# A change to a kernel

A Trainium2 kernel in Tile for eight cores. Each change is traced through the code before it is run; then its result is given, and at the end why.

## The inputs

From the reference program:

~~~python
kernel_name = 'mk_seq_postln_d1_jaxref_r8_c85992'
~~~

The reference program's inputs, by name, type and shape, before any split over the cores:

~~~text
L0_attn_h: bfloat16 [4, 1024, 128]
L0_attn_ln_w: bfloat16 [2, 128]
L0_attn_ln_b: bfloat16 [2, 128]
L0_attn_Wk: bfloat16 [2, 128, 128]
L0_attn_Wv: bfloat16 [2, 128, 128]
L0_attn_Wr: bfloat16 [2, 128, 128]
L0_attn_Wo: bfloat16 [2, 128, 128]
L0_ffn_router_w: bfloat16 [128, 8]
L0_ffn_router_b: bfloat16 [8]
L0_ffn_w_c_fc: bfloat16 [8, 128, 512]
L0_ffn_b_c_fc: bfloat16 [8, 1, 512]
L0_ffn_w_gate: bfloat16 [8, 128, 512]
L0_ffn_b_gate: bfloat16 [8, 1, 512]
L0_ffn_w_c_proj: bfloat16 [8, 512, 128]
L0_ffn_b_c_proj: bfloat16 [8, 1, 128]
~~~

## The kernel

This version passes the check below. Parts that the changes do not touch are left out, as marked.

~~~python
import numpy as np
import concourse.bass as bass
import concourse.tile as tile
from concourse import mybir
from concourse.replica_groups import get_cc_xor_peer_info
F32 = mybir.dt.float32
F16 = mybir.dt.float16
BF16 = mybir.dt.bfloat16
ALU = mybir.AluOpType
ACTF = mybir.ActivationFunctionType
AX = mybir.AxisListType
ENG = mybir.EngineType
NE = 4
CAP = 307
CP = 308
SP_ = 384
D = 128
CH = 256
NCH = 2
NT = 8
def input_shard_spec():
    batch = ("core_a", "core_b")
    return {
        "L0_attn_h": (batch, "hbm", None),
        "L0_ffn_w_c_fc": ("hbm", None, None),
        "L0_ffn_b_c_fc": ("hbm", None, None),
        "L0_ffn_w_gate": ("hbm", None, None),
        "L0_ffn_b_gate": ("hbm", None, None),
        "L0_ffn_w_c_proj": ("hbm", None, None),
        "L0_ffn_b_c_proj": ("hbm", None, None),
    }
class Env:
    pass
def kernel(tc, ins, outs):
# ... lines 35 to 37 left out
    with (
        tc.sbuf_pool(name="const", bufs=1) as cp,
        tc.sbuf_pool(name="work", bufs=3) as wp,
        tc.tile_pool(name="dram", bufs=1, space=bass.MemoryType.DRAM) as dp,
    ):
        g.cp, g.wp, g.dp = cp, wp, dp
# ... lines 44 to 47 left out
            with tc.psum_pool(name="ps2", bufs=1, reuse_waits="tile") as pp:
                _moe(tc, nc, cc, g, pp)
def _load(tc, nc, ins, g):
    cp = g.cp
    nc.scalar.preload_act_table_set("silu_and_others")
    hb = g.hb = cp.tile([128, NCH, 2, D], BF16, name="hb")
    hsrc = ins["L0_attn_h"][0].rearrange("(c p j) d -> p c j d", c=NCH, p=128)
    nc.sync.dma_start(out=hb[:], in_=hsrc)
    w_raw = g.w_raw = cp.tile([128, 4, 2, D], BF16, name="w_raw")
    def wload(eng, k, nm):
        eng.dma_start(out=w_raw[:, k], in_=ins[nm].rearrange("l e d -> e l d"))
    vec = g.vec = cp.tile([4, D], BF16, name="vec")
    fvec = g.fvec = cp.tile([32, D], BF16, name="fvec")
    wload(nc.scalar, 1, "L0_attn_Wv")
    wload(nc.sync, 0, "L0_attn_Wk")
    nc.sync.dma_start(out=vec[0:2], in_=ins["L0_attn_ln_w"][:, :])
    wload(nc.scalar, 2, "L0_attn_Wr")
    nc.sync.dma_start(out=vec[2:4], in_=ins["L0_attn_ln_b"][:, :])
    wload(nc.sync, 3, "L0_attn_Wo")
    nc.sync.dma_start(out=fvec[0:16], in_=ins["L0_ffn_b_c_fc"].rearrange("e o (t p) -> (e o t) p", p=128))
    nc.sync.dma_start(out=fvec[16:32], in_=ins["L0_ffn_b_gate"].rearrange("e o (t p) -> (e o t) p", p=128))
    rw = cp.tile([128, 8], BF16, name="rw")
    rb = g.rb = cp.tile([128, 8], BF16, name="rb")
    nc.sync.dma_start(out=rw[:], in_=ins["L0_ffn_router_w"][:, :])
    nc.sync.dma_start(out=rb[:], in_=ins["L0_ffn_router_b"][:].partition_broadcast(128))
    pid_s = nc.sync.partition_id()
    h4 = (pid_s % 2) * 4
    rwl = g.rwl = cp.tile([128, 2, NE], BF16, name="rwl")
    rbl = g.rbl = cp.tile([128, 2, NE], BF16, name="rbl")
    wfc = g.wfc = cp.tile([128, NE, 512], BF16, name="wfc")
    wga = g.wga = cp.tile([128, NE, 512], BF16, name="wga")
    wpr = g.wpr = cp.tile([128, NE, 4, D], BF16, name="wpr")
    nc.sync.dma_start(out=wga[:], in_=ins["L0_ffn_w_gate"].rearrange("e c h -> c e h"))
    nc.sync.dma_start(out=wfc[:], in_=ins["L0_ffn_w_c_fc"].rearrange("e c h -> c e h"))
    nc.sync.dma_start(out=wpr[:], in_=ins["L0_ffn_w_c_proj"].rearrange("e (t p) c -> p e t c", p=128))
    for k, o4 in enumerate((h4, 4 - h4)):
        nc.sync.dma_start(out=rwl[:, k], in_=ins["L0_ffn_router_w"][:, bass.ds(o4, 4)])
        nc.sync.dma_start(out=rbl[:, k], in_=ins["L0_ffn_router_b"][bass.ds(o4, 4)].partition_broadcast(128))
    bpr = g.bpr = cp.tile([128, NE, D], BF16, name="bpr")
    pin = g.pin = tc.keep_in_program_order
    g.carry = [cp.tile([128, 1], F32, name="carry%d" % l) for l in range(2)]
    for l in range(2):
        nc.gpsimd.memset(g.carry[l][:], 0.0)
    identf = g.identf = cp.tile([128, 128], F32, name="identf")
    nc.gpsimd.memset(identf[:], 0.0)
    nc.gpsimd.affine_select(out=identf[:], in_=identf[:], compare_op=ALU.not_equal, fill=1.0, base=0,
                            pattern=[[-1, 128]], channel_multiplier=1)
    identb = g.identb = cp.tile([128, 128], BF16, name="identb")
    nc.gpsimd.memset(identb[:], 0.0)
    nc.gpsimd.affine_select(out=identb[:], in_=identb[:], compare_op=ALU.not_equal, fill=1.0, base=0,
                            pattern=[[-1, 128]], channel_multiplier=1)
    zf = g.zf = cp.tile([128, 512], BF16, name="zf")
    g.zf_ins = pin(nc.vector.memset(zf[:], 0.0))
    mhalf = g.mhalf = cp.tile([128, 2], F32, name="mhalf")
    pin(nc.vector.memset(mhalf[:], -0.5))
    decay = g.decay = cp.tile([128, CH], F32, name="decay")
    pin(nc.vector.memset(decay[:], 0.95))
    zero = g.zero = cp.tile([128, CH], F32, name="zero")
    pin(nc.vector.memset(zero[:], 0.0))
    dk = g.dk = cp.tile([128, 2 * CH], F32, name="dk")
    for c in range(2):
        pin(nc.vector.tensor_tensor_scan(dk[:, c * CH:(c + 1) * CH], decay[:], zero[:],
                                         dk[:, c * CH - 1:c * CH] if c else 1.0, ALU.mult, ALU.add))
    identh = g.identh = cp.tile([128, 128], F16, name="identh")
    nc.gpsimd.tensor_copy(identh[:], identf[:])
    nc.gpsimd.memset(bpr[:], 0.0)
    ones = g.ones = cp.tile([128, 128], BF16, name="ones")
    lows = g.lows = cp.tile([128, 128], BF16, name="lows")
    sel4 = g.sel4 = cp.tile([128, NE, 128], BF16, name="sel4")
    rsel = g.rsel = cp.tile([128, 3, 128], BF16, name="rsel")
    nc.gpsimd.memset(ones[:], 1.0)
    nc.gpsimd.memset(lows[:], 0.0)
    g.lgp = cp.tile([128, NT, 8], F32, name="lgp")
    g.x1r = cp.tile([128, 4, D], BF16, name="x1r")
    g.recv1 = cp.tile([128, 2, 2 * D], BF16, name="recv1")
    g.recv2 = [cp.tile([128, 8, 2 * D], BF16, name="recv2_%d" % c) for c in range(2)]
    g.shared = [g.carry[0][:], g.carry[1][:], g.lgp[:], g.x1r[:], g.recv1[:], g.recv2[0][:], g.recv2[1][:]]
    nc.sync.dma_start(out=bpr[0:1], in_=ins["L0_ffn_b_c_proj"].rearrange("e o c -> o e c"))
    g.rw = rw
def _weights(tc, nc, g, psT, psW, pin, fill):
    cp, identb, w_raw = g.cp, g.identb, g.w_raw
    wT = g.wT = cp.tile([128, 3, 2, D], BF16, name="wT")
    woT = g.woT = cp.tile([128, 2, D], F32, name="woT")
    cols = g.cols = cp.tile([128, 4], F32, name="cols")
    colb = cp.tile([128, 2], BF16, name="colb")
    cb = g.cb = cp.tile([128, 6], F32, name="cb")
    pw = psW("pw", (128, 1024), BF16)
    for k in (1, 0, 2):
        for l in range(2):
            nc.tensor.transpose(pw[:, (k * 2 + l) * 128:(k * 2 + l + 1) * 128], w_raw[:, k, l], identb[:])
    pwv = pw[:, 0:768].rearrange("p (k l d) -> p k l d", k=3, l=2)
    pin(nc.vector.tensor_copy(wT[:, :, 0], pwv[:, :, 0]))
    g.w1_copy = lambda: nc.scalar.activation(wT[:, :, 1], pwv[:, :, 1], ACTF.Copy)
    pv = g.pv
    nc.tensor.transpose(pv[:, 0:4], g.vec[:], identb[0:4, 0:4])
    pin(nc.vector.tensor_copy(cols[:], pv[:, 0:4]))
    pin(nc.vector.tensor_copy(colb[:], pv[:, 2:4]))
    po = psW("pwo", (128, 1024), BF16)
    for l in range(2):
        nc.tensor.transpose(po[:, l * 128:(l + 1) * 128], w_raw[:, 3, l], identb[:])
    g.wo_copy = lambda: nc.scalar.activation(woT[:], po[:, 0:256].rearrange("p (l d) -> p l d", l=2), ACTF.Copy)
    pc = psT("pc")
    def bias_cols(l):
        for k in range(3):
            nc.tensor.matmul(pc[:, l * 3 + k:l * 3 + k + 1], lhsT=wT[:, k, l], rhs=colb[:, l:l + 1], start=True, stop=True)
        for k, f in enumerate((1.0, 0.025, 0.5)):
            pin(nc.vector.tensor_scalar(cb[:, k * 2 + l:k * 2 + l + 1], pc[:, l * 3 + k:l * 3 + k + 1], f, None, ALU.mult))
    g.bias_cols = bias_cols
def _late_consts(tc, nc, g):
    cp, lows, sel4, rsel = g.cp, g.lows, g.sel4, g.rsel
    P = nc.gpsimd
    P.memset(sel4[:], 0.0)
    P.memset(rsel[:], 0.0)
    P.affine_select(out=lows[:], in_=lows[:], compare_op=ALU.is_gt, fill=-1.0, base=0, pattern=[[1, 128]],
                    channel_multiplier=-1)
    iot = g.iot = cp.tile([128, CP], F16, name="iot")
    P.iota(iot[:], pattern=[[1, CP]], base=0, channel_multiplier=0, allow_small_or_imprecise_dtypes=True)
    for e in range(NE):
        row = 50 if e % 2 == 0 else 114
        P.affine_select(out=sel4[:, e, e:e + 1], in_=sel4[:, e, e:e + 1], compare_op=ALU.not_equal, fill=1.0, base=-row,
                        pattern=[[0, 1]], channel_multiplier=1)
    sidx = g.sidx = cp.tile([128, 5], F32, name="sidx")
    P.iota(sidx[:, 0:3], pattern=[[128, 3]], base=0, channel_multiplier=1, allow_small_or_imprecise_dtypes=True)
    P.iota(sidx[:, 3:5], pattern=[[128, 2]], base=64, channel_multiplier=1, allow_small_or_imprecise_dtypes=True)
    P.iota(sidx[64:128, 2:3], pattern=[[0, 1]], base=0, channel_multiplier=1, allow_small_or_imprecise_dtypes=True)
    rmask = g.rmask = cp.tile([128, NE, 8], BF16, name="rmask")
    P.memset(rmask[:], 1.0)
    P.memset(rmask[:, :, 0:1], 0.0)
    P.memset(rsel[0:1, 0], 1.0)
    P.memset(rsel[0:1, 1, 0:64], 1.0)
    P.memset(rsel[0:1, 2, 64:128], 1.0)
    g.a = []
    for e in range(NE):
        a = cp.tile([128, 4, SP_], BF16, name="a%d" % e)
        if e % 2:
            P.memset(a[:, :, 0:64], 0.0)
            P.memset(a[:, :, 64 + CAP:SP_], 0.0)
        else:
            P.memset(a[:, :, CAP:SP_], 0.0)
        g.a.append(a)
def _gate_consts(tc, nc, g):
    cp, P = g.cp, nc.gpsimd
    low = -1e30
    msk = cp.tile([128, 2, 2, 5, 8], F32, name="msk")
# ... lines 192 to 194 left out
        for pr in range(2):
# ... lines 196 to 199 left out
    gc = g.gc = cp.tile([128, 2, 2, 5, 8], F32, name="gc")
    rb = g.rbl[:].rearrange("p k e -> p (k e)").unsqueeze(1).to_broadcast([128, 20, 8])
    P.tensor_tensor(gc[:].rearrange("p v q t e -> p (v q t) e"), msk[:].rearrange("p v q t e -> p (v q t) e"), rb, ALU.add)
    gT16 = g.gT16 = cp.tile([128, 2, 512], F16, name="gT16")
    P.memset(gT16[:], 0.0)
def _ln_stats(tc, nc, wp, srcs, g, bufs=4, fills=(0, 0, 0)):
    n = len(srcs)
    st = wp.tile([128, n, 6], F32, name="st", bufs=bufs)
    mv = wp.tile([128, n, 2], F32, name="mv", bufs=bufs)
    ve = wp.tile([128, n], F32, name="ve", bufs=bufs)
    rs = wp.tile([128, n], F32, name="rs", bufs=bufs)
    nm = wp.tile([128, n], F32, name="nm", bufs=bufs)
    pin = tc.keep_in_program_order
    for i in range(n):
        k = pin(nc.vector.bn_stats(st[:, i], srcs[i]))
    if fills[0]:
        g.fill(k, fills[0])
    for i in range(n):
        pin(nc.vector.bn_aggr(mv[:, i], st[:, i]))
    k = pin(nc.vector.tensor_scalar(ve[:], mv[:, :, 1], 1e-5, None, ALU.add))
    if fills[1]:
        g.fill(k, fills[1])
    nc.gpsimd.tensor_tensor(rs[:], ve[:], g.mhalf[:], ALU.pow)
    def finish():
        k = finish.nm = pin(nc.vector.scalar_tensor_tensor(nm[:], mv[:, :, 0], -1.0, rs[:], ALU.mult, ALU.mult))
        if fills[2]:
            g.fill(k, fills[2])
        return rs, nm
    finish.rs, finish.ve = rs, k
    return finish
def _mix(tc, nc, cc, g, pp):
    cp, wp = g.cp, g.wp
    hb, identf, identb, decay, dk = g.hb, g.identf, g.identb, g.decay, g.dk
    def psT(name, shape=(128, 512), dt=F32):
        return pp.tile(list(shape), dt, name=name, tag="T", bufs=3)
    def psK(name, shape=(128, 512), dt=F32):
        return pp.tile(list(shape), dt, name=name, tag="K", bufs=2)
    def psW(name, shape=(128, 512), dt=F32):
        return pp.tile(list(shape), dt, name=name, tag="W", bufs=2)
    pin = g.pin
    F = pp.tile([128, 512], F32, name="F", tag="F", bufs=1)
    def fill(after, n):
        for _ in range(n):
            m = nc.tensor.matmul(F[:], lhsT=g.zf[:, 0:128], rhs=g.zf[:], start=True, stop=True)
            tc.add_manual_dep(m.ins, after.ins.name, mybir.DependencyInfo(mybir.DependencyClass.Sync,
                                                                         mybir.DependencyReason.DATA), reason="fill")
            pin(m)
    g.fill = fill
    fill(g.zf_ins, 10)
    x1f = g.x1f = cp.tile([128, 4, D], F32, name="x1f")
    x1b = g.x1b = cp.tile([128, 4, D], BF16, name="x1b")
    X1 = [None] * NCH
    V = nc.vector
    def stats(l, c):
        src = hb[:, c] if l == 0 else X1[c]
        return _ln_stats(tc, nc, wp, [src[:, j] for j in range(2)], g, fills=(2, 1, 0) if l else (0, 0, 0))
    def normed(l, c, fin):
        src = hb[:, c] if l == 0 else X1[c]
        rs, nm = fin()
        xn = wp.tile([128, 2, D], F32, name="xn")
        nc.scalar.activation(xn[:, 0], src[:, 0], ACTF.Identity, bias=nm[:, 0:1], scale=rs[:, 0:1])
        pin(V.tensor_scalar(xn[:, 1], src[:, 1], rs[:, 1:2], nm[:, 1:2], ALU.mult, ALU.add))
        pt = psT("pt")
        ptv = pt[:, 0:CH].rearrange("d (p j) -> d j p", j=2)
        for j in range(2):
            nc.tensor.transpose(ptv[:, j], xn[:, j], identf[:])
        return pt
    def kvr(l, c, pt):
        hi = wp.tile([128, CH], F16, name="hi")
        lo = wp.tile([128, CH], F16, name="lo")
# ... lines 270 to 272 left out
        dst = [pk[:, 0:CH], pk[:, CH:2 * CH], pt[:, CH:2 * CH]]
# ... lines 274 to 277 left out
        nc.tensor.matmul(dst[2], lhsT=wT[:, 2, l], rhs=hi[:], start=True, stop=False, skip_group_check=True)
        nc.tensor.matmul(dst[2], lhsT=wT[:, 2, l], rhs=lo[:], start=False, stop=True, skip_group_check=True)
        return dst
    def value(l, pv):
        vs = wp.tile([128, CH], F32, name="vs")
        pin(nc.scalar.activation(vs[:], pv, ACTF.Identity, bias=cb[:, 2 + l:3 + l], scale=0.025))
        return vs
    def gate(l, c, pr):
        tn = wp.tile([128, CH], F32, name="tn")
        pin(nc.scalar.activation(tn[:], pr, ACTF.Tanh, bias=cb[:, 4 + l:5 + l], scale=0.5))
        th = wp.tile([128, CH], F32, name="th")
        pin(nc.scalar.activation(th[:], tn[:], ACTF.Copy, bias=1.0))
        q = wp.tile([128, CH], F32, name="q", bufs=4)
        nc.gpsimd.tensor_tensor(q[:], th[:], dk[:, c * CH:(c + 1) * CH], ALU.mult)
        return th, q
    def prod(l, k, vs):
        kv = wp.tile([128, CH], F32, name="kv")
        g.last = pin(V.scalar_tensor_tensor(kv[:], k, cb[:, l:l + 1], vs[:], ALU.add, ALU.mult))
        return kv
    def scan(kv, S_prev):
        S = wp.tile([128, CH], F32, name="S", bufs=4)
        init = 0.0 if S_prev is None else S_prev[:, CH - 1:CH]
        g.last = pin(V.tensor_tensor_scan(S[:], decay[:, 0:CH], kv[:], init, ALU.mult, ALU.add))
        return S
    def gated(th, S):
        y0 = wp.tile([128, CH], F32, name="y0", bufs=4)
        g.last = pin(V.tensor_tensor(y0[:], th[:], S[:], ALU.mult))
        return y0
    def back(l, c, y0, q):
        y = wp.tile([128, CH], F32, name="y")
        pin(V.scalar_tensor_tensor(y[:], q[:], g.carry[l][:], y0[:], ALU.mult, ALU.add))
        yv = y[:].rearrange("e (p j) -> e j p", j=2)
        W = psW("W")
# ... lines 311 to 314 left out
        x = wp.tile([128, 2, D], F32, name="x", tag="x%d" % l, bufs=3)
# ... lines 316 to 318 left out
    def carry(l, S):
        for arm in tc.SwitchCoreId([ENG.Pool]):
            r = arm.logical % 8
            peer = get_cc_xor_peer_info(arm.logical, 1, node_id_4=arm.node_id_4)
            if r % 2 == 0:
                cc.remote_dma(g.carry[l][:], S[:, CH - 1:CH], remote_sem=cc.sems[l], pid=peer.peer_pid,
                              routing_id=peer.peer_routing_id, dma_engine_mask=peer.peer_dma_mask)
            else:
                cc.wait_inc(cc.sems[l], bin(peer.peer_dma_mask).count("1"), acquire=[g.carry[l][:]])
    g.pv = psT("pv", (128, 1024), BF16)
    fin = [stats(0, c) for c in range(NCH)]
    for l in range(2):
        pt = [normed(l, c, fin[c]) for c in range(NCH)]
# ... lines 332 to 356 left out
        W = [back(l, c, *yq[c]) for c in range(NCH)]
# ... lines 358 to 363 left out
    fcols = g.fcols = cp.tile([128, 32], F32, name="fcols")
# ... lines 365 to 369 left out
    rwc = cp.tile([128, 8], F32, name="rwc")
    sw = cp.tile([128, 8], F32, name="sw")
# ... lines 372 to 379 left out
    for c in range(NCH):
        x = W[c][0]
        pt = psT("pt1")
        for j in range(2):
            nc.tensor.transpose(pt[:, j * 128:(j + 1) * 128], x[:, j], identf[:])
        xT = wp.tile([128, 2, D], F32, name="xT")
# ... lines 386 to 400 left out
    def swap(sem, pairs, acquire):
        for arm in tc.SwitchCoreId([ENG.Pool]):
            peer = get_cc_xor_peer_info(arm.logical, 1, node_id_4=arm.node_id_4)
            dst, src = pairs(arm.logical % 2)
            cc.remote_dma(dst, src, remote_sem=sem, pid=peer.peer_pid, routing_id=peer.peer_routing_id,
                          dma_engine_mask=peer.peer_dma_mask)
            cc.wait_inc(sem, bin(peer.peer_dma_mask).count("1"), acquire=acquire)
    def own(h):
        v = g.lgp[:, 4 * h:4 * h + 4].rearrange("p i e -> p (i e)")
        return v, v
# ... lines 411 to 416 left out
def _moe(tc, nc, cc, g, pp):
    cp, wp, dp = g.cp, g.wp, g.dp
    lgp, identh, x1f, fcols = g.lgp, g.identh, g.x1f, g.fcols
    x1b = [g.x1r[:, i] for i in range(4)] + [g.x1b[:, i] for i in range(4)]
    def psA(name, shape=(128, 512), dt=F32):
        return pp.tile(list(shape), dt, name=name, tag="A", bufs=3)
    def psB(name, shape=(128, 512), dt=F32):
        return pp.tile(list(shape), dt, name=name, tag="B", bufs=3)
    O = [pp.tile([128, 4, D], F32, name="O%d" % h, tag="O%d" % h, bufs=1) for h in range(2)]
    def fill(after, n):
        for _ in range(n):
            m = nc.tensor.matmul(O[0][:], lhsT=g.zf[:, 0:128], rhs=g.zf[:], start=True, stop=False, skip_group_check=True)
            tc.add_manual_dep(m.ins, after.ins.name, mybir.DependencyInfo(mybir.DependencyClass.Sync,
                                                                         mybir.DependencyReason.DATA), reason="fill")
            pin(m)
    pin = g.pin
    V = nc.vector
    def small(shape, name, dt=F32):
        return cp.tile([128, *shape], dt, name=name)
# ... lines 436 to 445 left out
    for h in range(1, 2):
        pin(nc.tensor.matmul(O[h][:], lhsT=g.zf[:, 0:128], rhs=g.hb[:], start=True, stop=False, skip_group_check=True))
    nc.vector.tensor_tensor(oh1[:], lgp[:], bc(m1[:]), ALU.is_equal)
    nc.vector.scalar_tensor_tensor(lg2[:], oh1[:], -1e30, lgp[:], ALU.mult, ALU.add)
    nc.vector.tensor_tensor(oh[:, 0], lgp[:, :, bass.ds(hv4, NE)], bc4(m1[:]), ALU.is_equal)
    nc.vector.tensor_reduce(m2[:], lg2[:], AX.X, ALU.max)
    nc.vector.tensor_tensor(oh[:, 1], lg2[:, :, bass.ds(hv4, NE)], bc4(m2[:]), ALU.is_equal)
    psb = small([NE, 8], "psb", BF16)
    ohq = oh[:].rearrange("p k (c j) e -> p (k c) j e", j=2)
    nc.vector.tensor_tensor(psb[:].rearrange("p e q -> p q e"), ohq[:, :, 0], ohq[:, :, 1], ALU.add)
    pi = small([NE, 8], "pi", BF16)
    nc.vector.tensor_tensor_scan(pi[:].rearrange("p e q -> p (e q)"), g.rmask[:].rearrange("p e q -> p (e q)"),
                                 psb[:].rearrange("p e q -> p (e q)"), 0.0, ALU.mult, ALU.add)
    pb = psB("pbase")
    pin(nc.tensor.matmul(pb[:, 0:32], lhsT=g.lows[:], rhs=psb[:].rearrange("p e q -> p (e q)"), start=True, stop=False))
    nc.tensor.matmul(pb[:, 0:32], lhsT=g.ones[:], rhs=pi[:].rearrange("p e q -> p (e q)"), start=False, stop=True)
    cm = small([8, 2, NE], "cm")
    base = pb[:, 0:32].rearrange("p (e q) -> p q e", q=8)
    ohv = ohq
    k = nc.vector.scalar_tensor_tensor(cm[:, :, 0], base, 1.0, ohv[:, :, 0], ALU.add, ALU.mult)
    b2 = small([8, NE], "b2")
    nc.vector.scalar_tensor_tensor(b2[:], base, 1.0, ohv[:, :, 0], ALU.add, ALU.add)
    nc.vector.tensor_tensor(cm[:, :, 1], b2[:], ohv[:, :, 1], ALU.mult)
    fill(k, 4)
    posd = small([NT, NE], "posd")
    cmg = cm[:].rearrange("p (k c) j e -> p k (c j) e", k=2)
    for s in range(2):
        w = bass.ds(4 - hv4 if s == 0 else hv4, 4)
        nc.vector.scalar_tensor_tensor(posd[:, 4 * s:4 * s + 4], cmg[:, 0, w], -1.0, cmg[:, 1, w], ALU.add, ALU.add)
    pg = small([NE, NT], "pg", F16)
    nc.vector.tensor_copy(pg[:].rearrange("p e i -> p i e"), posd[:])
    drow = dp.tile([2, NE, 2, 512], F16, name="drow")
    def rows(q, src):
        pt = psB("prow", (32, 1024), F16)
        nc.tensor.transpose(pt[:, 0:128], src[:].rearrange("p e i -> p (e i)"), identh[:])
        sb = cp.tile([32, 128], F16, name="row%d" % q)
        pin(nc.scalar.activation(sb[:], pt[:, 0:128], ACTF.Copy))
        nc.sync.dma_start(out=drow[q].rearrange("e h (i p) -> (e h i) p", p=128), in_=sb[:])
    pos = cp.tile([128, NE, 2, 512], F16, name="pos")
    def positions():
        rows(0, pg)
        for pr in range(2):
            src = drow[0, 2 * pr:2 * pr + 2].rearrange("e h t -> e (h t)")
            nc.sync.dma_start(out=pos[:, 2 * pr:2 * pr + 2].rearrange("p e s t -> p e (s t)"), in_=src.partition_broadcast(128))
    gT = cp.tile([128, 2, 512], BF16, name="gT")
    dm = small([NT], "dm")
    pth = small([NT], "pth")
    p12 = small([2, NT], "p12")
    g12 = small([2, NT, NE], "g12")
    gbf = small([NT, NE], "gbf")
    gov = small([NE, NT], "gov", F16)
    def over_a():
        pin(V.tensor_tensor(dm[:], m1[:], m2[:], ALU.subtract))
        pin(nc.scalar.activation(pth[:], dm[:], ACTF.Tanh, scale=0.5))
    def over_b():
        pin(V.tensor_scalar(p12[:, 0], pth[:], 0.5, 0.5, ALU.mult, ALU.add))
        pin(V.tensor_scalar(p12[:, 1], pth[:], -0.5, 0.5, ALU.mult, ALU.add))
    def over_c():
        pin(V.tensor_tensor(g12[:].rearrange("p k i e -> p (k i) e"), oh[:].rearrange("p k i e -> p (k i) e"),
                            p12[:].rearrange("p k i -> p (k i)").unsqueeze(2).to_broadcast([128, 2 * NT, NE]), ALU.mult))
    def over_d():
        for s in range(2):
            w = bass.ds(4 - hv4 if s == 0 else hv4, 4)
            pin(V.tensor_tensor(gbf[:, 4 * s:4 * s + 4], g12[:, 0, w], g12[:, 1, w], ALU.add))
    def over_e():
        pin(V.scalar_tensor_tensor(gov[:].rearrange("p e i -> p i e"), posd[:], float(CAP) - 0.5, gbf[:], ALU.is_gt, ALU.mult))
        rows(1, gov)
        nc.sync.dma_start(out=g.gT16[0:4], in_=drow[1])
        nc.gpsimd.tensor_copy(gT[:], g.gT16[:])
    Sm = cp.tile([128, NE, NT, CP], BF16, name="Sm")
    xd = cp.tile([128, NE, SP_], BF16, name="xd")
    P = cp.tile([128, 2, 5, 2, 512], BF16, name="P")
    gs = cp.tile([128, 2, 5], F32, name="gs")
    for e in range(NE):
        if e % 2:
            nc.gpsimd.memset(xd[:, e, 0:64], 0.0)
            nc.gpsimd.memset(xd[:, e, 64 + CAP:SP_], 0.0)
        else:
            nc.gpsimd.memset(xd[:, e, CAP:SP_], 0.0)
    def onehot(e, i, eng=None):
        x = (eng or V).tensor_scalar(Sm[:, e, i], g.iot[:], posd[:, i, e:e + 1], None, ALU.is_equal)
        if eng is None:
            pin(x)
    acc = {}
    def dispatch(e, i):
        if i == 0:
            acc[e] = psB("acc")
        nc.tensor.matmul(acc[e][:, 0:CAP], lhsT=x1b[i], rhs=Sm[:, e, i, 0:CAP], start=(i == 0), stop=(i == NT - 1))
    def dispatched(e):
        off = 64 * (e % 2)
        pin(nc.scalar.activation(xd[:, e, off:off + CAP], acc[e][:, 0:CAP], ACTF.Copy))
    us = {}
    def hidden(n):
        e, t = divmod(n, 4)
        off = 64 * (e % 2)
        pga = psA("pga")
        ph = psA("ph")
        nc.tensor.matmul(pga[:, 0:CAP], lhsT=g.wga[:, e, t * 128:(t + 1) * 128], rhs=xd[:, e, off:off + CAP], start=True, stop=True)
        nc.tensor.matmul(ph[:, 0:CAP], lhsT=g.wfc[:, e, t * 128:(t + 1) * 128], rhs=xd[:, e, off:off + CAP], start=True, stop=True)
        gsb = wp.tile([128, CP], F32, name="gsb")
        pin(nc.scalar.activation(gsb[:, 0:CAP], pga[:, 0:CAP], ACTF.Identity, bias=fcols[:, 16 + n:17 + n]))
        u = us[n] = wp.tile([128, CP], F32, name="u")
        pin(V.scalar_tensor_tensor(u[:, 0:CAP], ph[:, 0:CAP], fcols[:, n:n + 1], gsb[:, 0:CAP], ALU.add, ALU.mult))
    def silu(n):
        e, t = divmod(n, 4)
        off = 64 * (e % 2)
        pin(nc.scalar.activation(g.a[e][:, t, off:off + CAP], us[n][:, 0:CAP], ACTF.Silu))
    sg = {}
    def gates_a(pr):
        pgs = psB("pgs")
        parts = (((0, 0),), ((0, 1),), ((0, 2), (1, 0)), ((1, 1),), ((1, 2),))
        for ti, part in enumerate(parts):
            for n, (eo, ch) in enumerate(part):
                nc.tensor.matmul(pgs[:, ti * 8:ti * 8 + 8], lhsT=xd[:, 2 * pr + eo, ch * 128:(ch + 1) * 128],
                                 rhs=g.rwl[:].rearrange("p k e -> p (k e)"), start=(n == 0), stop=(n == len(part) - 1))
        zb = wp.tile([128, 2, 5, 8], F32, name="zb")
        pin(V.tensor_tensor(zb[:].rearrange("p v t e -> p v (t e)"), pgs[:, 0:40].unsqueeze(1).to_broadcast([128, 2, 40]),
                            g.gc[:, :, pr].rearrange("p v t e -> p v (t e)"), ALU.add))
        sg[pr] = zb
    def gates_b(pr):
        mx = wp.tile([128, 2, 5], F32, name="mx")
        pin(V.tensor_reduce(mx[:], sg[pr][:], AX.X, ALU.max))
        sg[pr] = mx
    def gates_c(pr):
        df = wp.tile([128, 5], F32, name="df")
        pin(V.tensor_tensor(df[:], sg[pr][:, 0], sg[pr][:, 1], ALU.subtract))
        tg = wp.tile([128, 5], F32, name="tg")
        pin(nc.scalar.activation(tg[:], df[:], ACTF.Tanh, scale=0.5))
        sg[pr] = tg
    def gates_d(pr):
        pin(V.tensor_scalar(gs[:, pr], sg[pr][:], 0.5, 0.5, ALU.mult, ALU.add))
    prow = ((0, 0, 128, 0), (1, 0, 128, 0), (2, 0, 64, 0), (2, 64, 128, 1), (3, 0, 128, 1), (4, 0, 128, 1))
    def pbuild(pr, k, eng=None):
        ti, r0, r1, eo = prow[k]
        x = (eng or V).tensor_scalar(P[r0:r1, pr, ti], pos[r0:r1, 2 * pr + eo], g.sidx[r0:r1, ti:ti + 1],
                                     gs[r0:r1, pr, ti:ti + 1], ALU.is_equal, ALU.mult)
        if eng is None:
            pin(x)
    v = lambda p, i: p[:, i * 128:(i + 1) * 128]
    o = [cp.tile([128, 5, D], BF16, name="o%d" % pr) for pr in range(2)]
    po = {}
    def project(e, t):
        pr, odd = divmod(e, 2)
        if not odd and t == 0:
            po[pr] = (psB("po1"), psB("po2"))
        po1, po2 = po[pr]
        tiles = ((v(po2, 0), 2, False), (v(po2, 1), 0, False), (v(po2, 2), 0, False)) if odd else \
            ((v(po1, 0), 0, True), (v(po1, 1), 0, False), (v(po2, 0), 1, True))
        if t == 0:
            for dst, sel, fresh in tiles:
                pin(nc.tensor.matmul(dst, lhsT=g.rsel[:, sel], rhs=g.bpr[:, e], start=fresh, stop=False, skip_group_check=True))
        for n, (dst, sel, fresh) in enumerate(tiles):
            nc.tensor.matmul(dst, lhsT=g.a[e][:, t, n * 128:(n + 1) * 128], rhs=g.wpr[:, e, t], start=False,
                             stop=(t == 3), skip_group_check=True)
    def projected(e):
        pr, odd = divmod(e, 2)
        po1, po2 = po[pr]
        if odd:
            pin(nc.scalar.activation(o[pr][:, 2:5], po2[:, 0:384].rearrange("p (c d) -> p c d", c=3), ACTF.Copy))
        else:
            pin(nc.scalar.activation(o[pr][:, 0:2], po1[:, 0:256].rearrange("p (c d) -> p c d", c=2), ACTF.Copy))
    def combine(pr, tiles, halves=(0, 1)):
        for s in halves:
            for i in range(4):
                for ti in tiles:
                    nc.tensor.matmul(O[s][:, i], lhsT=P[:, pr, ti, s, i * 128:(i + 1) * 128], rhs=o[pr][:, ti], start=False,
                                     stop=False, skip_group_check=True)
    for i in range(NT):
        onehot(3, i, nc.gpsimd)
    for i in range(NT):
        onehot(0, i)
        dispatch(0, i)
        if i == 0:
            pin(V.tensor_copy(pg[:].rearrange("p e i -> p i e"), posd[:]))
            positions()
    for i in range(NT):
        onehot(1, i)
    dispatched(0)
    for n in range(16):
        hidden(n)
        if n:
            silu(n - 1)
        if n == 0:
            for i in range(NT):
                dispatch(1, i)
        if n < 4:
            for i in (2 * n, 2 * n + 1):
                onehot(2, i)
                dispatch(2, i)
        if n == 1:
            dispatched(1)
        if n == 3:
            gates_a(0)
            over_a()
        if n == 4:
            gates_b(0)
            over_b()
        if n == 5:
            gates_c(0)
            over_c()
        if n == 6:
            dispatched(2)
            gates_d(0)
            over_d()
            pbuild(0, 0)
            pbuild(0, 4, nc.gpsimd)
            pbuild(0, 5, nc.gpsimd)
        if 5 <= n < 9:
            dispatch(3, 2 * (n - 5))
            dispatch(3, 2 * (n - 5) + 1)
        if n in (7, 8, 9):
            pbuild(0, n - 6)
        if 5 <= n < 9:
            project(0, n - 5)
        if n == 9:
            dispatched(3)
            projected(0)
            over_e()
            project(1, 0)
            project(1, 1)
        if n == 10:
            gates_a(1)
            project(1, 2)
            project(1, 3)
            combine(0, (0, 1))
        if n == 11:
            projected(1)
            gates_b(1)
            gates_c(1)
        if n == 12:
            gates_d(1)
            pbuild(1, 4, nc.gpsimd)
            pbuild(1, 5, nc.gpsimd)
            pbuild(1, 0)
        if n == 13:
            pbuild(1, 1)
            combine(0, (2, 3, 4))
            for t in range(4):
                project(2, t)
        if n == 14:
            pbuild(1, 2)
        if n == 15:
            projected(2)
            pbuild(1, 3)
            combine(1, (0, 1))
            for t in range(3):
                project(3, t)
    silu(15)
    project(3, 3)
    projected(3)
    p8 = psB("p8")
    for e in range(NE):
        nc.tensor.matmul(p8[:, 0:D], lhsT=g.sel4[:, e], rhs=o[e // 2][:, 2 if e % 2 == 0 else 4], start=(e == 0),
                         stop=(e == NE - 1))
    r8 = cp.tile([128, D], BF16, name="r8")
    nc.scalar.activation(r8[:], p8[:, 0:D], ACTF.Copy)
    for s in range(2):
        combine(1, (2, 3, 4), (s,))
        for i in range(4):
            nc.tensor.matmul(O[s][:, i], lhsT=gT[:, s, i * 128:(i + 1) * 128], rhs=r8[:], start=False, stop=True,
                             skip_group_check=True)
    pb16 = cp.tile([128, 512], BF16, name="pb16")
    Of = [O[h][:].rearrange("p i d -> p (i d)") for h in range(2)]
    nc.scalar.activation(pb16[:], Of[0], ACTF.Copy)
    x1h = x1f[:].rearrange("p i d -> p (i d)")
    t1 = cp.tile([128, 2, 256], F32, name="t1")
    for c in range(2):
        nc.vector.tensor_tensor(t1[:, c], Of[1][:, c * 256:(c + 1) * 256], x1h[:, c * 256:(c + 1) * 256], ALU.add)
    s1 = cc.sems[4]
    for arm in tc.SwitchCoreId([ENG.Pool]):
        peer = get_cc_xor_peer_info(arm.logical, 1, node_id_4=arm.node_id_4)
        cc.remote_dma(g.recv1[:].rearrange("p c f -> p (c f)"), pb16[:], remote_sem=s1, pid=peer.peer_pid,
                      routing_id=peer.peer_routing_id, dma_engine_mask=peer.peer_dma_mask)
        cc.wait_inc(s1, bin(peer.peer_dma_mask).count("1"), acquire=[g.recv1[:]])
    of = g.out.rearrange("b (h c p j) d -> c p (b h) (j d)", h=2, c=2, p=128)
    yo = [cp.tile([128, 2, D], BF16, name="yo%d" % c) for c in range(2)]
    zs, fin = [], []
    for c in range(2):
        z = cp.tile([128, 2, D], F32, name="z%d" % c)
        tc.keep_in_program_order(nc.vector.tensor_tensor(z[:].rearrange("p j d -> p (j d)"), t1[:, c], g.recv1[:, c], ALU.add))
        fin.append(_ln_stats(tc, nc, wp, [z[:, j] for j in range(2)], g))
        zs.append(z)
    for c in range(2):
        rs, nm = fin[c]()
        nc.scalar.activation(yo[c][:, 0], zs[c][:, 0], ACTF.Identity, bias=nm[:, 0:1], scale=rs[:, 0:1])
        nc.vector.tensor_scalar(yo[c][:, 1], zs[c][:, 1], rs[:, 1:2], nm[:, 1:2], ALU.mult, ALU.add)
    for c in range(2):
        for arm in tc.SwitchCoreId([ENG.Pool, ENG.SP, ENG.Activation]):
            r = arm.logical % 8
            tot = 0
            if r:
                peer = get_cc_xor_peer_info(arm.logical, r, node_id_4=arm.node_id_4)
                cc.remote_dma(g.recv2[c][:, r], yo[c][:].rearrange("p j d -> p (j d)"), remote_sem=cc.sems[5 + c],
                              pid=peer.peer_pid, routing_id=peer.peer_routing_id, dma_engine_mask=peer.peer_dma_mask)
            else:
                nc.scalar.dma_start(out=of[c, :, 0], in_=yo[c][:].rearrange("p j d -> p (j d)"))
                for q in range(1, 8):
# ... lines 743 to 747 left out
~~~

## The check

Each version is built for the chip and then run in the instruction-level simulator with its race detector on. The run must end, and the outputs must be finite and agree with the reference within bounds. A version can fail by a data race, a semaphore race, a deadlock, NaN or inf, wrong values, a read of memory that it has not written, or a refusal by the build. The simulator fills memory that was never written with NaN and refuses most reads of bytes that still belong to an earlier tile. Tile gives a tile its slot at its first write; tiles of one tag take their slots in the order in which the code first writes them, while other ready work may be reordered; a deadlock over slots is found when the kernel is built.

## Change 1, to the kernel above

~~~diff
--- before.py
+++ after.py
@@ -83,7 +83,8 @@
     for k, o4 in enumerate((h4, 4 - h4)):
         nc.sync.dma_start(out=rwl[:, k], in_=ins["L0_ffn_router_w"][:, bass.ds(o4, 4)])
         nc.sync.dma_start(out=rbl[:, k], in_=ins["L0_ffn_router_b"][bass.ds(o4, 4)].partition_broadcast(128))
-    bpr = g.bpr = cp.tile([128, NE, D], BF16, name="bpr")
+    bpr = g.bpr = cp.tile([128, D], BF16, name="bpr")
+    gT = g.gT = cp.tile([128, 2, 512], BF16, name="gT")
     pin = g.pin = tc.keep_in_program_order
     g.carry = [cp.tile([128, 1], F32, name="carry%d" % l) for l in range(2)]
     for l in range(2):
@@ -114,7 +115,6 @@
     ones = g.ones = cp.tile([128, 128], BF16, name="ones")
     lows = g.lows = cp.tile([128, 128], BF16, name="lows")
     sel4 = g.sel4 = cp.tile([128, NE, 128], BF16, name="sel4")
-    rsel = g.rsel = cp.tile([128, 3, 128], BF16, name="rsel")
     nc.gpsimd.memset(ones[:], 1.0)
     nc.gpsimd.memset(lows[:], 0.0)
     g.lgp = cp.tile([128, NT, 8], F32, name="lgp")
@@ -122,7 +122,7 @@
     g.recv1 = cp.tile([128, 2, 2 * D], BF16, name="recv1")
     g.recv2 = [cp.tile([128, 8, 2 * D], BF16, name="recv2_%d" % c) for c in range(2)]
     g.shared = [g.carry[0][:], g.carry[1][:], g.lgp[:], g.x1r[:], g.recv1[:], g.recv2[0][:], g.recv2[1][:]]
-    nc.sync.dma_start(out=bpr[0:1], in_=ins["L0_ffn_b_c_proj"].rearrange("e o c -> o e c"))
+    nc.sync.dma_start(out=bpr[4:8], in_=ins["L0_ffn_b_c_proj"].rearrange("e o c -> (e o) c"))
     g.rw = rw
 def _weights(tc, nc, g, psT, psW, pin, fill):
     cp, identb, w_raw = g.cp, g.identb, g.w_raw
@@ -154,10 +154,9 @@
             pin(nc.vector.tensor_scalar(cb[:, k * 2 + l:k * 2 + l + 1], pc[:, l * 3 + k:l * 3 + k + 1], f, None, ALU.mult))
     g.bias_cols = bias_cols
 def _late_consts(tc, nc, g):
-    cp, lows, sel4, rsel = g.cp, g.lows, g.sel4, g.rsel
+    cp, lows, sel4 = g.cp, g.lows, g.sel4
     P = nc.gpsimd
     P.memset(sel4[:], 0.0)
-    P.memset(rsel[:], 0.0)
     P.affine_select(out=lows[:], in_=lows[:], compare_op=ALU.is_gt, fill=-1.0, base=0, pattern=[[1, 128]],
                     channel_multiplier=-1)
     iot = g.iot = cp.tile([128, CP], F16, name="iot")
@@ -170,12 +169,13 @@
     P.iota(sidx[:, 0:3], pattern=[[128, 3]], base=0, channel_multiplier=1, allow_small_or_imprecise_dtypes=True)
     P.iota(sidx[:, 3:5], pattern=[[128, 2]], base=64, channel_multiplier=1, allow_small_or_imprecise_dtypes=True)
     P.iota(sidx[64:128, 2:3], pattern=[[0, 1]], base=0, channel_multiplier=1, allow_small_or_imprecise_dtypes=True)
+    P.affine_select(out=sidx[0:64, 2:3], in_=sidx[0:64, 2:3], compare_op=ALU.is_gt, fill=-7.0, base=CAP - 256,
+                    pattern=[[0, 1]], channel_multiplier=-1)
+    P.affine_select(out=sidx[:, 4:5], in_=sidx[:, 4:5], compare_op=ALU.is_gt, fill=-7.0, base=CAP - 192,
+                    pattern=[[0, 1]], channel_multiplier=-1)
     rmask = g.rmask = cp.tile([128, NE, 8], BF16, name="rmask")
     P.memset(rmask[:], 1.0)
     P.memset(rmask[:, :, 0:1], 0.0)
-    P.memset(rsel[0:1, 0], 1.0)
-    P.memset(rsel[0:1, 1, 0:64], 1.0)
-    P.memset(rsel[0:1, 2, 64:128], 1.0)
     g.a = []
     for e in range(NE):
         a = cp.tile([128, 4, SP_], BF16, name="a%d" % e)
@@ -200,8 +200,7 @@
     gc = g.gc = cp.tile([128, 2, 2, 5, 8], F32, name="gc")
     rb = g.rbl[:].rearrange("p k e -> p (k e)").unsqueeze(1).to_broadcast([128, 20, 8])
     P.tensor_tensor(gc[:].rearrange("p v q t e -> p (v q t) e"), msk[:].rearrange("p v q t e -> p (v q t) e"), rb, ALU.add)
-    gT16 = g.gT16 = cp.tile([128, 2, 512], F16, name="gT16")
-    P.memset(gT16[:], 0.0)
+    P.memset(g.gT[:], 0.0)
 def _ln_stats(tc, nc, wp, srcs, g, bufs=4, fills=(0, 0, 0)):
     n = len(srcs)
     st = wp.tile([128, n, 6], F32, name="st", bufs=bufs)
@@ -474,26 +473,26 @@
         nc.vector.scalar_tensor_tensor(posd[:, 4 * s:4 * s + 4], cmg[:, 0, w], -1.0, cmg[:, 1, w], ALU.add, ALU.add)
     pg = small([NE, NT], "pg", F16)
     nc.vector.tensor_copy(pg[:].rearrange("p e i -> p i e"), posd[:])
-    drow = dp.tile([2, NE, 2, 512], F16, name="drow")
-    def rows(q, src):
-        pt = psB("prow", (32, 1024), F16)
-        nc.tensor.transpose(pt[:, 0:128], src[:].rearrange("p e i -> p (e i)"), identh[:])
-        sb = cp.tile([32, 128], F16, name="row%d" % q)
+    drow = dp.tile([NE, 2, 512], F16, name="drow")
+    grow = dp.tile([2, NE, 2, 512], BF16, name="grow")
+    def rows(dst, src, ident, n, dt, name):
+        pt = psB("prow", (n, 1024), dt)
+        pin(nc.tensor.transpose(pt[:, 0:128], src, ident))
+        sb = cp.tile([n, 128], dt, name=name)
         pin(nc.scalar.activation(sb[:], pt[:, 0:128], ACTF.Copy))
-        nc.sync.dma_start(out=drow[q].rearrange("e h (i p) -> (e h i) p", p=128), in_=sb[:])
+        nc.sync.dma_start(out=dst, in_=sb[:])
     pos = cp.tile([128, NE, 2, 512], F16, name="pos")
     def positions():
-        rows(0, pg)
+        rows(drow.rearrange("e h (i p) -> (e h i) p", p=128), pg[:].rearrange("p e i -> p (e i)"), identh[:], 32, F16, "prw")
         for pr in range(2):
-            src = drow[0, 2 * pr:2 * pr + 2].rearrange("e h t -> e (h t)")
+            src = drow[2 * pr:2 * pr + 2].rearrange("e h t -> e (h t)")
             nc.sync.dma_start(out=pos[:, 2 * pr:2 * pr + 2].rearrange("p e s t -> p e (s t)"), in_=src.partition_broadcast(128))
-    gT = cp.tile([128, 2, 512], BF16, name="gT")
+    gT = g.gT
     dm = small([NT], "dm")
     pth = small([NT], "pth")
     p12 = small([2, NT], "p12")
     g12 = small([2, NT, NE], "g12")
-    gbf = small([NT, NE], "gbf")
-    gov = small([NE, NT], "gov", F16)
+    gg = small([2, NE, NT], "gg", BF16)
     def over_a():
         pin(V.tensor_tensor(dm[:], m1[:], m2[:], ALU.subtract))
         pin(nc.scalar.activation(pth[:], dm[:], ACTF.Tanh, scale=0.5))
@@ -506,12 +505,12 @@
     def over_d():
         for s in range(2):
             w = bass.ds(4 - hv4 if s == 0 else hv4, 4)
-            pin(V.tensor_tensor(gbf[:, 4 * s:4 * s + 4], g12[:, 0, w], g12[:, 1, w], ALU.add))
+            pin(V.tensor_tensor(gg[:, 1, :, 4 * s:4 * s + 4].rearrange("p e i -> p i e"), g12[:, 0, w], g12[:, 1, w], ALU.add))
     def over_e():
-        pin(V.scalar_tensor_tensor(gov[:].rearrange("p e i -> p i e"), posd[:], float(CAP) - 0.5, gbf[:], ALU.is_gt, ALU.mult))
-        rows(1, gov)
-        nc.sync.dma_start(out=g.gT16[0:4], in_=drow[1])
-        nc.gpsimd.tensor_copy(gT[:], g.gT16[:])
+        pin(V.scalar_tensor_tensor(gg[:, 0], posd[:].rearrange("p i e -> p e i"), float(CAP) - 0.5, gg[:, 1], ALU.is_gt, ALU.mult))
+    def over_f():
+        rows(grow.rearrange("q e h (i p) -> (q e h i) p", p=128), gg[:].rearrange("p q e i -> p (q e i)"), g.identb[:], 64, BF16, "grw")
+        nc.sync.dma_start(out=gT[0:8], in_=grow.rearrange("q e h t -> (q e) h t"))
     Sm = cp.tile([128, NE, NT, CP], BF16, name="Sm")
     xd = cp.tile([128, NE, SP_], BF16, name="xd")
     P = cp.tile([128, 2, 5, 2, 512], BF16, name="P")
@@ -530,7 +529,7 @@
     def dispatch(e, i):
         if i == 0:
             acc[e] = psB("acc")
-        nc.tensor.matmul(acc[e][:, 0:CAP], lhsT=x1b[i], rhs=Sm[:, e, i, 0:CAP], start=(i == 0), stop=(i == NT - 1))
+        pin(nc.tensor.matmul(acc[e][:, 0:CAP], lhsT=x1b[i], rhs=Sm[:, e, i, 0:CAP], start=(i == 0), stop=(i == NT - 1)))
     def dispatched(e):
         off = 64 * (e % 2)
         pin(nc.scalar.activation(xd[:, e, off:off + CAP], acc[e][:, 0:CAP], ACTF.Copy))
@@ -540,8 +539,8 @@
         off = 64 * (e % 2)
         pga = psA("pga")
         ph = psA("ph")
-        nc.tensor.matmul(pga[:, 0:CAP], lhsT=g.wga[:, e, t * 128:(t + 1) * 128], rhs=xd[:, e, off:off + CAP], start=True, stop=True)
-        nc.tensor.matmul(ph[:, 0:CAP], lhsT=g.wfc[:, e, t * 128:(t + 1) * 128], rhs=xd[:, e, off:off + CAP], start=True, stop=True)
+        pin(nc.tensor.matmul(pga[:, 0:CAP], lhsT=g.wga[:, e, t * 128:(t + 1) * 128], rhs=xd[:, e, off:off + CAP], start=True, stop=True))
+        pin(nc.tensor.matmul(ph[:, 0:CAP], lhsT=g.wfc[:, e, t * 128:(t + 1) * 128], rhs=xd[:, e, off:off + CAP], start=True, stop=True))
         gsb = wp.tile([128, CP], F32, name="gsb")
         pin(nc.scalar.activation(gsb[:, 0:CAP], pga[:, 0:CAP], ACTF.Identity, bias=fcols[:, 16 + n:17 + n]))
         u = us[n] = wp.tile([128, CP], F32, name="u")
@@ -556,8 +555,8 @@
         parts = (((0, 0),), ((0, 1),), ((0, 2), (1, 0)), ((1, 1),), ((1, 2),))
         for ti, part in enumerate(parts):
             for n, (eo, ch) in enumerate(part):
-                nc.tensor.matmul(pgs[:, ti * 8:ti * 8 + 8], lhsT=xd[:, 2 * pr + eo, ch * 128:(ch + 1) * 128],
-                                 rhs=g.rwl[:].rearrange("p k e -> p (k e)"), start=(n == 0), stop=(n == len(part) - 1))
+                pin(nc.tensor.matmul(pgs[:, ti * 8:ti * 8 + 8], lhsT=xd[:, 2 * pr + eo, ch * 128:(ch + 1) * 128],
+                                     rhs=g.rwl[:].rearrange("p k e -> p (k e)"), start=(n == 0), stop=(n == len(part) - 1)))
         zb = wp.tile([128, 2, 5, 8], F32, name="zb")
         pin(V.tensor_tensor(zb[:].rearrange("p v t e -> p v (t e)"), pgs[:, 0:40].unsqueeze(1).to_broadcast([128, 2, 40]),
                             g.gc[:, :, pr].rearrange("p v t e -> p v (t e)"), ALU.add))
@@ -569,6 +568,9 @@
     def gates_c(pr):
         df = wp.tile([128, 5], F32, name="df")
         pin(V.tensor_tensor(df[:], sg[pr][:, 0], sg[pr][:, 1], ALU.subtract))
+        sg[pr] = df
+    def gates_t(pr):
+        df = sg[pr]
         tg = wp.tile([128, 5], F32, name="tg")
         pin(nc.scalar.activation(tg[:], df[:], ACTF.Tanh, scale=0.5))
         sg[pr] = tg
@@ -589,14 +591,11 @@
         if not odd and t == 0:
             po[pr] = (psB("po1"), psB("po2"))
         po1, po2 = po[pr]
-        tiles = ((v(po2, 0), 2, False), (v(po2, 1), 0, False), (v(po2, 2), 0, False)) if odd else \
-            ((v(po1, 0), 0, True), (v(po1, 1), 0, False), (v(po2, 0), 1, True))
-        if t == 0:
-            for dst, sel, fresh in tiles:
-                pin(nc.tensor.matmul(dst, lhsT=g.rsel[:, sel], rhs=g.bpr[:, e], start=fresh, stop=False, skip_group_check=True))
-        for n, (dst, sel, fresh) in enumerate(tiles):
-            nc.tensor.matmul(dst, lhsT=g.a[e][:, t, n * 128:(n + 1) * 128], rhs=g.wpr[:, e, t], start=False,
-                             stop=(t == 3), skip_group_check=True)
+        tiles = ((v(po2, 0), False), (v(po2, 1), False), (v(po2, 2), False)) if odd else \
+            ((v(po1, 0), True), (v(po1, 1), False), (v(po2, 0), True))
+        for n, (dst, first) in enumerate(tiles):
+            pin(nc.tensor.matmul(dst, lhsT=g.a[e][:, t, n * 128:(n + 1) * 128], rhs=g.wpr[:, e, t], start=first and t == 0,
+                                 stop=(t == 3), skip_group_check=True))
     def projected(e):
         pr, odd = divmod(e, 2)
         po1, po2 = po[pr]
@@ -608,8 +607,8 @@
         for s in halves:
             for i in range(4):
                 for ti in tiles:
-                    nc.tensor.matmul(O[s][:, i], lhsT=P[:, pr, ti, s, i * 128:(i + 1) * 128], rhs=o[pr][:, ti], start=False,
-                                     stop=False, skip_group_check=True)
+                    pin(nc.tensor.matmul(O[s][:, i], lhsT=P[:, pr, ti, s, i * 128:(i + 1) * 128], rhs=o[pr][:, ti], start=False,
+                                         stop=False, skip_group_check=True))
     for i in range(NT):
         onehot(3, i, nc.gpsimd)
     for i in range(NT):
@@ -617,76 +616,93 @@
         dispatch(0, i)
         if i == 0:
             pin(V.tensor_copy(pg[:].rearrange("p e i -> p i e"), posd[:]))
+        if i == 1:
             positions()
+    over_a()
     for i in range(NT):
         onehot(1, i)
+    for i in range(5):
+        dispatch(1, i)
     dispatched(0)
     for n in range(16):
         hidden(n)
         if n:
             silu(n - 1)
+        if n < 4:
+            onehot(2, 2 * n)
+            onehot(2, 2 * n + 1)
         if n == 0:
-            for i in range(NT):
+            for i in range(5, NT):
                 dispatch(1, i)
-        if n < 4:
-            for i in (2 * n, 2 * n + 1):
-                onehot(2, i)
-                dispatch(2, i)
-        if n == 1:
+        if n == 2:
             dispatched(1)
+        if 2 <= n < 6:
+            dispatch(2, 2 * (n - 2))
+            dispatch(2, 2 * (n - 2) + 1)
+        if 5 <= n < 9:
+            dispatch(3, 2 * (n - 5))
+            dispatch(3, 2 * (n - 5) + 1)
         if n == 3:
             gates_a(0)
-            over_a()
         if n == 4:
             gates_b(0)
             over_b()
+            gates_c(0)
         if n == 5:
-            gates_c(0)
+            gates_t(0)
             over_c()
+            gates_d(0)
+            pbuild(0, 4, nc.gpsimd)
+            pbuild(0, 5, nc.gpsimd)
         if n == 6:
             dispatched(2)
-            gates_d(0)
             over_d()
-            pbuild(0, 0)
-            pbuild(0, 4, nc.gpsimd)
-            pbuild(0, 5, nc.gpsimd)
-        if 5 <= n < 9:
-            dispatch(3, 2 * (n - 5))
-            dispatch(3, 2 * (n - 5) + 1)
-        if n in (7, 8, 9):
+        if 6 <= n < 10:
             pbuild(0, n - 6)
-        if 5 <= n < 9:
-            project(0, n - 5)
+        if n == 6:
+            project(0, 0)
+            project(0, 1)
+        if n == 7:
+            over_e()
+            project(0, 2)
+        if n == 8:
+            over_f()
+            project(0, 3)
         if n == 9:
             dispatched(3)
             projected(0)
-            over_e()
             project(1, 0)
             project(1, 1)
+            combine(0, (0,))
         if n == 10:
             gates_a(1)
+            gates_b(1)
             project(1, 2)
+            combine(0, (1,))
+        if n == 11:
+            gates_c(1)
             project(1, 3)
-            combine(0, (0, 1))
-        if n == 11:
-            projected(1)
-            gates_b(1)
-            gates_c(1)
         if n == 12:
+            gates_t(1)
             gates_d(1)
-            pbuild(1, 4, nc.gpsimd)
             pbuild(1, 5, nc.gpsimd)
             pbuild(1, 0)
+            projected(1)
+            project(2, 0)
+            combine(0, (2,))
         if n == 13:
             pbuild(1, 1)
-            combine(0, (2, 3, 4))
-            for t in range(4):
-                project(2, t)
+            project(2, 1)
+            project(2, 2)
+            combine(0, (3,))
         if n == 14:
             pbuild(1, 2)
+            project(2, 3)
+            combine(0, (4,))
         if n == 15:
             projected(2)
             pbuild(1, 3)
+            pbuild(1, 4)
             combine(1, (0, 1))
             for t in range(3):
                 project(3, t)
@@ -695,18 +711,19 @@
     projected(3)
     p8 = psB("p8")
     for e in range(NE):
-        nc.tensor.matmul(p8[:, 0:D], lhsT=g.sel4[:, e], rhs=o[e // 2][:, 2 if e % 2 == 0 else 4], start=(e == 0),
-                         stop=(e == NE - 1))
+        pin(nc.tensor.matmul(p8[:, 0:D], lhsT=g.sel4[:, e], rhs=o[e // 2][:, 2 if e % 2 == 0 else 4], start=(e == 0),
+                             stop=(e == NE - 1)))
     r8 = cp.tile([128, D], BF16, name="r8")
-    nc.scalar.activation(r8[:], p8[:, 0:D], ACTF.Copy)
+    pin(V.tensor_tensor(r8[:], p8[:, 0:D], g.bpr[:], ALU.add))
     for s in range(2):
         combine(1, (2, 3, 4), (s,))
         for i in range(4):
-            nc.tensor.matmul(O[s][:, i], lhsT=gT[:, s, i * 128:(i + 1) * 128], rhs=r8[:], start=False, stop=True,
-                             skip_group_check=True)
+            pin(nc.tensor.matmul(O[s][:, i], lhsT=gT[:, s, i * 128:(i + 1) * 128], rhs=r8[:], start=False, stop=True,
+                                 skip_group_check=True))
     pb16 = cp.tile([128, 512], BF16, name="pb16")
     Of = [O[h][:].rearrange("p i d -> p (i d)") for h in range(2)]
-    nc.scalar.activation(pb16[:], Of[0], ACTF.Copy)
+    nc.scalar.activation(pb16[:, 0:256], Of[0][:, 0:256], ACTF.Copy)
+    pin(V.tensor_copy(pb16[:, 256:512], Of[0][:, 256:512]))
     x1h = x1f[:].rearrange("p i d -> p (i d)")
     t1 = cp.tile([128, 2, 256], F32, name="t1")
     for c in range(2):
~~~

### Trace

1. The hunks, in order.
 - `_load`: `bpr` goes from [128, NE, D] to [128, D]; `gT` [128, 2, 512] BF16 moves here; `rsel` goes; the bias DMA now writes `bpr[4:8]`.
 - `_late_consts`: the `rsel` fills go; two `affine_select` calls rewrite `sidx[0:64, 2:3]` and `sidx[:, 4:5]`.
 - `_gate_consts`: `gT16` goes; the memset is on `g.gT`.
 - `_moe`, rows: `drow` loses an axis, a DRAM tile `grow` is added, `rows` takes dst, ident, n, dtype, name, and its transpose is pinned.
 - `over_d`, `over_e`, new `over_f`: `gg` [128, 2, 4, 8] BF16 replaces `gbf` and `gov`; `over_f` holds the second `rows` call (tag B).
 - `dispatch`, `hidden`, `gates_a`, `project`, `combine`, `p8` matmuls: pinned; `project` loses its bias matmuls and starts on t == 0.
 - `gates_c` is split with `gates_t`.
 - Schedule: many stages move to other n.
 - Tail: `r8` is a VectorE add of `p8` and `bpr`; the `pb16` copy is split over two engines.

2. `bpr`. Who writes rows 0..3 and 8..127? `nc.gpsimd.memset(bpr[:], 0.0)` stays and precedes the DMA to `bpr[4:8]`, [4, 128] from "(e o) c" with o = 1. Rows 4..7 hold the four biases and the rest zero. Every byte is written before `r8` reads it.

3. The bias now arrives through the gate. `p8` row e is `sel4[:, e]` picking row 50 (even e) or 114 (odd e): 256 + 50 = 306 and 192 + 114 = 306, the last slot, CAP - 1. Rows 4..127 of `p8` are zero, so `r8` rows 0..3 are the last slot's output and rows 4..7 the biases. `gT` rows 0..3 come from `gg[:, 0]`, rows 4..7 from `gg[:, 1]`, since `grow` is read as "(q e) h t". A token gets its gate times the bias once, and an overflowing token also the gate times slot 306. For a token that does not overflow, the sums agree with the old form, where the bias sat inside `o`.

4. Does a pad slot still match a token? First call: keep while 51 - p > 0, so p = 50 (slot 306) stays and p = 51 becomes -7. Second: keep while 115 - p > 0, so p = 114 (192 + 114 = 306) stays. Pads hold -7, which no intended slot index uses. The instructions that wrote these columns are earlier in the code and Tile tracks the overlap.

5. `project`'s starts. For pr = 0, t = 0: `v(po1, 0)` starts, `v(po1, 1)` does not, `v(po2, 0)` starts. The Trainium skill's PSUM page says the first flag clears the bits of the whole bank for the quadrants written, so the second column block of `po1` finds clear bits and overwrites. Expert 1 adds onto `v(po2, 0)`, and its blocks 1 and 2 find clear bits. In `v(po2, 0)`, `a` is zero outside each expert's own rows. The values close.

6. `rows` shapes. First call: (32, 1024) F16, 2048 bytes, one bank. Second: (64, 1024) BF16, also 2048 bytes; input [128, 64] BF16, `identb` BF16, output `pt[0:64, 0:128]`. The column order (q e i), with i = 4h + i', fits "(q e h i) p". `r8` on VectorE reads one PSUM and one SBUF operand, which is legal.

7. Tag B has `bufs=3`. Its users are `pbase`, `acc`, `prow`, `pgs`, `po1`, `po2`, `p8`. First trips: `pbase` takes slot 1, `acc[0]` slot 2 at `dispatch(0, 0)`, and `prow` slot 3 at i == 1. `acc[1]` then needs the slot of `pbase`, which is freed once `cm` and `b2` have read it; neither waits on a later PE instruction. `dispatched(0)` frees `acc[0]`, and the first `rows` copy frees `prow`.

8. Middle trips. At n = 2 `dispatched(1)` comes before `dispatch(2, 0)`; `acc[2]` takes a free slot. At n = 3 `gates_a(0)` takes `pgs`, whose reader `zb` follows at once. At n = 5 `dispatch(3, 0)` first writes `acc[3]`, beside the still live `acc[2]`. At n = 6 `dispatched(2)` frees `acc[2]`, then `project(0, 0)` first writes `po1` and, as its third block, `po2`. Live now: `acc[3]`, `po1`, `po2`, which is all three slots.

9. n = 7 has `over_e`, which uses VectorE only and no PSUM. n = 8 runs `hidden(8)`, `silu(7)`, `dispatch(3, 6)`, `dispatch(3, 7)`, `pbuild(0, 2)`, `over_f()`, `project(0, 3)`. `over_f` calls `rows`, which asks `psB("prow", ...)` and writes it with `pin(nc.tensor.transpose(...))`. Can any of the three slots be freed by then?
 - `acc[3]`: its only reader is `dispatched(3)`, at n = 9.
 - `po1`: its reader is `projected(0)`, at n = 9, and it still lacks `project(0, 3)`.
 - `po2`: its reader is `projected(1)`, now at n = 12.

10. Could the scheduler run `dispatched(3)` earlier, since `dispatch(3, 7)` is already issued? It is `pin(nc.scalar.activation(...))`. Ahead of it in ScalarE's pinned order stands the copy in `rows`, `pin(nc.scalar.activation(sb[:], pt[:, 0:128], ACTF.Copy))`, which reads the very transpose that has no slot. Also ahead is the `gsb` activation of `hidden(9)`, whose matmuls are pinned on TensorE behind that transpose. So `dispatched(3)` waits on the transpose by two chains.

11. Could `po1` come free first? `projected(0)` needs `project(0, 3)`, which is pinned on TensorE after the transpose, and it is pinned on ScalarE after `dispatched(3)`. `po2` needs expert 1's matmuls, later still on TensorE. No slot can be released before the transpose, and the transpose cannot start without one. The former code called `over_e` after `dispatched(3)` and `projected(0)`, with two slots freed; the move to n = 8 removed that.

12. Remaining places. `gates_t(1)` follows `gates_c(1)` and precedes `gates_d(1)`. `combine(0, (0,))` at n = 9 follows `projected(0)`. The two `pb16` copies read the same bank of O[0] from ScalarE and VectorE; Tile serializes a same-bank pair of two engines, so no collision. The `msk` fill lies partly in lines left out, and the verdict does not need it.

13. Weighing: values, operands and first writes close. The slot cycle at n = 8 is held by printed pins and does not depend on timing: the fourth tag-B tile is requested while three are live, each one's release ordered behind that tile's own write. The forecast is a deadlock over slots, found as the kernel is built.

Verdict before the run: it deadlocks (chance of passing: 3 in 100).

### Result

The version deadlocked.

~~~text
concourse.bass_interp.DeadlockException: Deadlock detected!
Tile prow_3924 (needed by I-3925, InstMatmult from kernel.py::480) is waiting for a slot of tag 'B' of pool 'ps2' (bufs=3); all of that tag's slots are held by acc_3864, po1_3888, po2_3889.
If the tiles on a line above must be live at the same time, raise bufs= for their tag or give some of them another tag.
Core 0, ins I-3927, InstActivation from kernel.py::482 deadlocked waiting for instruction I-3925, InstMatmult from kernel.py::480 to complete in instruction I-3927
Core 0, ins I-3928, InstDMACopy from kernel.py::483 deadlocked waiting for instruction I-3927, InstActivation from kernel.py::482 to complete in instruction I-3928
Core 0, ins I-3929, InstDMACopy from kernel.py::513 deadlocked waiting for instruction I-3928, InstDMACopy from kernel.py::483 to complete in instruction I-3929
Core 0, ins I-3930, InstMatmult from kernel.py::597 deadlocked waiting for instruction I-3925, InstMatmult from kernel.py::480 to start in instruction I-3930
Core 0, ins I-3931, InstMatmult from kernel.py::597 deadlocked waiting for instruction I-3930, InstMatmult from kernel.py::597 to start in instruction I-3931
Core 0, ins I-3932, InstMatmult from kernel.py::597 deadlocked waiting for instruction I-3931, InstMatmult from kernel.py::597 to start in instruction I-3932
Core 0, ins I-3935, InstMatmult from kernel.py::542 deadlocked waiting for instruction I-3932, InstMatmult from kernel.py::597 to start in instruction I-3935
Core 0, ins I-3936, InstMatmult from kernel.py::543 deadlocked waiting for instruction I-3935, InstMatmult from kernel.py::542 to start in instruction I-3936
Core 0, ins I-3938, InstActivation from kernel.py::545 deadlocked waiting for instruction I-3935, InstMatmult from kernel.py::542 to complete in instruction I-3938
Core 0, ins I-3938, InstActivation from kernel.py::545 deadlocked waiting for instruction I-3927, InstActiv
~~~

## Trying a fix

Steps 9 to 11 found this fault: prow_3924, needed by I-3925, is the second prow, asked for at n == 8, and acc_3864, po1_3888 and po2_3889 are acc[3], po1 and po2. The repair has to ask after dispatched(3) and projected(0), at n == 9.

~~~diff
--- before.py
+++ after.py
@@ -667,9 +667,9 @@
             project(0, 2)
         if n == 8:
-            over_f()
             project(0, 3)
         if n == 9:
             dispatched(3)
             projected(0)
+            over_f()
             project(1, 0)
             project(1, 1)
~~~

At n == 9 both readers stand before the transpose, so prow finds two releasable slots beside po2. At n == 10 pgs takes the other or reuses one; at n == 12 prow and pgs have been read before the second po1 and po2 come, and p8 finds a free slot. PSUM size does not change. What remains is a value fault or race that the build failure hid, in the new bias path or left-out lines. Chance of passing: 85 in 100.

The patched version passed the check.

The run confirms that with `over_f()` after `projected(0)` at n == 9 the build ends and the check passes; the patched version was not run on a chip. The patch cures the fault. The words "has to ask after dispatched(3) and projected(0)" are stricter than the rule: `prow` needs one free slot, and `dispatched(3)` alone ahead of `over_f()` would release the slot of `acc[3]`; that order was not run. The patch gives up the earlier place of the second `rows` call, one n later and no longer ahead of `project(0, 3)`; `over_e()` stays at n == 7. A tile from `psA` at n == 8 might keep the place, untested.

## Why change 1 failed

The check's rules decide the case: a tile takes its slot at its first write, and a deadlock over slots is found at the build. The pins and `bufs=3` are in the code. Before the change, `rows(1, gov)` ran inside `over_e()`, called at n == 9 behind `dispatched(3)` and `projected(0)`, so two holders had their readers ahead of the new tile.

On a chip. The build stops while the instructions are being ordered, so no program exists and nothing reaches a chip.

The trace in hindsight. Step 9 decided it, and steps 10 and 11 close the escape by running `dispatched(3)` or `projected(0)` early. Step 12 names the left-out `msk` lines and does not lean on them. The patched version keeps the changes examined in steps 2 to 6, so the passing run covers their values together: the bias through `gT` and `r8`, the -7 in `sidx`, and the starts in `project`. The two `pb16` copies are likewise kept.

To carry over. When a schedule change moves the first write of a pool tile, or the last use of another tile of its tag, list the live tiles of that tag at the first write. If they hold all the slots, check that at least one of them can be released without waiting, by a pin or by a dependency, on that very write.
